# A change to a kernel

A Trainium2 kernel in raw Bass. Each change is traced through the code before it is run; then its result is given, and at the end why.

## The inputs

From the reference program:

~~~python
kernel_name = 'mk_seq_postln_d1_jaxref_r8_22b81a'
_drawn_inputs = setup_inputs
def setup_inputs(seed: int=0):
    np.random.seed(seed)
    _w = jnp.asarray
    def _L0_attn_setup():
        import jax, jax.numpy as jnp
        import numpy as np
        DIM = 512
        N_HEADS = 32
        N_KV_HEADS = 8
        HEAD_DIM = DIM // N_HEADS
        N_REP = N_HEADS // N_KV_HEADS
        ROPE_BASE = 500000.0
        B, S = (2, 256)
        def _rope_cos_sin(seq_len, head_dim):
            inv_freq = 1.0 / ROPE_BASE ** (jnp.arange(0, head_dim, 2, dtype=jnp.float32) / head_dim)
            t = jnp.arange(seq_len, dtype=jnp.float32)
            freqs = jnp.outer(t, inv_freq)
            return (jnp.cos(freqs), jnp.sin(freqs))
        def _apply_rope(x, cos, sin):
            half = x.shape[-1] // 2
            x1, x2 = (x[..., :half], x[..., half:])
            return jnp.concatenate([x1 * cos - x2 * sin, x2 * cos + x1 * sin], axis=-1)
        key = jax.random.key(seed)
        k1, k2, k3 = jax.random.split(key, 3)
        x = jax.random.normal(k1, (B, S, DIM), dtype=jnp.float32)
        qkv_out = (N_HEADS + 2 * N_KV_HEADS) * HEAD_DIM
        w_qkv = jax.random.normal(k2, (qkv_out, DIM), dtype=jnp.float32) * DIM ** (-0.5)
        w_o = jax.random.normal(k3, (DIM, DIM), dtype=jnp.float32) * DIM ** (-0.5)
        return {'x': x, 'w_qkv': w_qkv, 'w_o': w_o}
    _L0_attn_in = _L0_attn_setup()
    def _L0_ffn_setup():
        import jax, jax.numpy as jnp
        import numpy as np
        B, S, D, O, E, R = (4, 256, 512, 512, 8, 16)
        SCALING = 32.0 / 16.0
        MAX_THRESHOLD = 0.125
        key = jax.random.key(seed)
        ks = jax.random.split(key, 8)
        return {'x': jax.random.normal(ks[0], (B, S, D), jnp.float32), 'W_base': jax.random.normal(ks[1], (O, D), jnp.float32) * (1.0 / np.sqrt(D)), 'b_base': jax.random.normal(ks[2], (O,), jnp.float32) * 0.02, 'W_gate': jax.random.normal(ks[3], (E, D), jnp.float32) * (1.0 / np.sqrt(D)), 'W_thr': jax.random.normal(ks[4], (D,), jnp.float32) * (1.0 / np.sqrt(D)), 'b_thr': jax.random.normal(ks[5], (1,), jnp.float32) * 0.02, 'A_w': jax.random.normal(ks[6], (E, R, D), jnp.float32) * (1.0 / np.sqrt(D)), 'B_w': jax.random.normal(ks[7], (E, O, R), jnp.float32) * (1.0 / np.sqrt(R))}
    _L0_ffn_in = _L0_ffn_setup()
    _d = {'L0_attn_x': _L0_attn_in['x'], 'L0_attn_w_qkv': _L0_attn_in['w_qkv'], 'L0_attn_w_o': _L0_attn_in['w_o'], 'L0_ffn_W_base': _L0_ffn_in['W_base'], 'L0_ffn_b_base': _L0_ffn_in['b_base'], 'L0_ffn_W_gate': _L0_ffn_in['W_gate'], 'L0_ffn_W_thr': _L0_ffn_in['W_thr'], 'L0_ffn_b_thr': _L0_ffn_in['b_thr'], 'L0_ffn_A_w': _L0_ffn_in['A_w'], 'L0_ffn_B_w': _L0_ffn_in['B_w']}
    _x0 = _d['L0_attn_x']
    _d['L0_attn_x'] = jax.random.normal(jax.random.fold_in(jax.random.key(seed), 1), (4, 256, 512), dtype=_x0.dtype)
    del _x0
    return _d
def setup_inputs(seed=0):
    import zlib
    import numpy as np
    out = dict(_drawn_inputs(seed))
    spreads = {}
    factors = {'L0_ffn_b_base': 5.53}
    for name, (base, spread) in spreads.items():
        noise = np.random.default_rng([zlib.crc32(name.encode()), seed]).standard_normal(out[name].shape)
        drawn = base * np.exp(spread * noise) if base else spread * noise
        out[name] = jnp.asarray(drawn.astype(out[name].dtype))
    for name, factor in factors.items():
        out[name] = (out[name] * factor).astype(out[name].dtype)
    return out
~~~

## The kernel

This version passes the check below. Parts that the changes do not touch are left out, as marked.

~~~python
from contextlib import ExitStack
import math
import concourse.bass as bass
from concourse import mybir
F32 = mybir.dt.float32
F32R = mybir.dt.float32r
BF16 = mybir.dt.bfloat16
F16 = mybir.dt.float16
ALU = mybir.AluOpType
ACT = mybir.ActivationFunctionType
AX = mybir.AxisListType
P = 128
B, S, D = 4, 256, 512
NT = S // P
KC = D // P
G, R, DH = 8, 4, 16
H = G * R
QK = (R + 1) * P
QKV = QK + G * DH
E, LR = 8, 16
AG = E * LR + E + 2
EPS = 1e-5
SCALING = 2.0
MAX_THRESHOLD = 0.125
SCALE = 1.0 / math.sqrt(DH)
Q_PARTS = (0, 1, 0, 1, 2, 0)
K_PARTS = (0, 0, 1, 1, 0, 2)
ROWS = 16 * len(Q_PARTS)
PAIRS = G // 2
QUAD = 2 * DH
UNITS = B * G
PCOLS = R * S + R * P
MASKED = -1e37
WARM_UP = 56
WAIT_WARM = 44
PROBS = 3
GROUP = 2
GROUPS = G // GROUP
V_RING = 3
LAG_ST, LAG_PV = 4, 5
STEPS = UNITS + LAG_PV
PLAN = {
    0: "q12.2 |", 1: "q12.3 |", 2: "q20.0 | q20.1", 3: "q20.2 q20.3 | q21.0", 4: "q21.1 | q21.2 q21.3", 5: "q22.0 | q22.1",
    6: "q22.2 | q22.3", 7: "| q30.0", 8: "q30.1 | q30.2", 9: "q30.3 | q31.0", 10: "q31.1 | q31.2", 11: "q31.3 w00.0 | w00.1",
    12: "w00.2 | w01.0", 13: "w01.1 |", 14: "w00.3 | w01.2", 15: "w01.3 | q32.0 q32.1", 16: "| q32.2 q32.3", 17: "y00 |",
    18: "y01 a00.0 | a00.1", 19: "a00.2 a00.3 | w10.0", 20: "w10.1 | w10.2", 21: "w11.0 w11.1 | w11.2",
    22: "h00 w10.3 |", 23: "h01 w11.3 | f00.0 f00.1", 24: "f00.2 f00.3 | f01.0", 25: "y10 f01.1 f01.2 | f01.3",
    26: "y11 a10.0 | a10.1", 27: "a10.2 a10.3 | w20.0", 28: "w20.1 | w20.2", 29: "w21.0 w21.1 | w21.2",
    30: "h10 w20.3 |", 31: "h11 w21.3 | f10.0 f10.1", 32: "f10.2 f10.3 f11.0 |", 33: "y20 f11.1 f11.2 f11.3 |",
    34: "y21 a20.0 a20.1 |", 35: "a20.2 a20.3 w30.0 w30.1 |", 36: "w30.2 w31.0 w31.1 w31.2 |",
    37: "w30.3 w31.3 f20.0 f20.1 f20.2 h20 f21.0 y30 f20.3 h21 a30.0 a30.1 y31 f21.1 a30.2 a30.3 f21.2 f21.3 "
        "f30.0 f30.1 f30.2 f30.3 f31.0 f31.1 f31.2 f31.3 h30 h31 |",
}
HEAD = (("qkv", 1, 0), ("qkv", 1, 1))
EVACUATED = {0: HEAD[1:]}
SPLIT_STEP = {(1, 0): 0, (1, 1): 1, (1, 2): 2, (2, 0): 6, (2, 1): 7, (2, 2): 8, (3, 0): 14, (3, 1): 15, (3, 2): 18}
FILL_STEP = {1: 3, 2: 11, 3: 20}
CHUNK_STEP = (2, 3, 4, 5, 6, 7, 8, 9, 10, 12)
X_HIGH_STEP, X_LOW_STEP = 4, 5
KINDS = {"q": "qkv", "w": "wo", "y": "yT", "a": "adapt", "f": "ffn", "h": "hT"}
X_TOK_STEP = (11, 17, 25, 33)
def build(nc, xT, x, wqkv, wo, wb, ag, bw, bbase, bthr, tab, out):
    ctx = ExitStack()
    with ctx:
        def sb(name, shape, dt):
            return ctx.enter_context(nc.sbuf_tensor(name, shape, dt))
        def sem(name):
            return ctx.enter_context(nc.semaphore(name))
        raw = sb("raw", [P, 3 * QKV], F32)
        s_buf, y_buf = (raw[:, i * NT * D:(i + 1) * NT * D].rearrange("p (t d) -> p t d", t=NT) for i in range(2))
        h_w = raw[:, 2 * NT * D:2 * NT * D + NT * E * LR].rearrange("p (t n) -> p t n", t=NT)
        wq = sb("wq", [P, 2, KC, QKV], F32R)
        wq_hi, wq_lo = wq[:, 0, :, :], wq[:, 1, :, :]
        spare_hi = wq_hi[:, :, :].rearrange("p k n -> p (k n)")
        wo_hi, wo_lo = (sb(n, [P, KC, D], F32R) for n in ("wo_hi", "wo_lo"))
# ... lines 76 to 125 left out
        score = [ctx.enter_context(nc.psum_tensor(f"score{i}", [P, 512], F32)) for i in range(2)]
        st = [ctx.enter_context(nc.psum_tensor(f"st{i}", [P, 512], F32)) for i in range(2)]
        o_ps = ctx.enter_context(nc.psum_tensor("o_ps", [P, 512], F32))
        accs = [ctx.enter_context(nc.psum_tensor(f"acc{i}", [P, 512], F32)) for i in range(2)]
        turn_ps = ctx.enter_context(nc.psum_tensor("turn", [P, 512], F32))
# ... lines 131 to 154 left out
        def s_of(b):
            return late_s if b % 2 else s_buf
        def y_of(b):
            return late_y if b % 2 else y_buf
        def yT_of(b):
            return late_yT if b % 2 else (yT_hi, yT_lo)
        def hT_of(b):
            return late_hT if b % 2 else (hT_hi, hT_lo)
        LN, EVAC = ("wo", "ffn"), ("qkv", "wo", "ffn")
        ACC, TURN = ("qkv", "wo", "adapt", "ffn"), ("max", "yT", "hT")
        def pieces(j, late):
            found = []
            for word in PLAN.get(j, "|").split("|")[late].split():
                name, _, q = word.partition(".")
                found.append(((KINDS[name[0]], int(name[1]), int(name[2])), int(q) if q else None))
            return found
        def turns(j, late):
            now = [task for task, q in pieces(j, late) if q is None]
            if not late and j % GROUP == 0 and 0 < j <= UNITS:
                now.insert(0, ("max", (j - 1) // G, (j // GROUP - 1) % GROUPS))
            return now
        def dense_of(j):
            return [task for late in (False, True) for task, q in pieces(j, late) if q == 3]
        def evacuated(j):
            return [*EVACUATED.get(j, ()), *dense_of(j - 1)]
# ... lines 180 to 182 left out
        def nth(task, kinds):
            return sum(t[0] in kinds for t in order[:order.index(task)])
        def starts(j, late):
            found = pieces(j, late)
            return [("value", t[1], 2) if (t[0], t[2], q) == ("qkv", 2, 2) else t for t, q in found
                    if q == 0 or (t[0], t[2], q) == ("qkv", 2, 2)]
# ... lines 189 to 199 left out
        def bank(task):
            return banks[task]
        def last_user(task):
            users = [t for t in begun if banks[t] is banks[task]]
            i = users.index(task)
            return users[i - 1] if i else None
# ... lines 206 to 214 left out
        def held(n):
            if n < first_chunks:
                place = (raw[:, 0:2 * S], raw[:, 2 * S:4 * S], raw[:, 4 * S:8 * S], x_tok[:, :, :].rearrange("p t d -> p (t d)"))[n]
                return place.rearrange("p (k n) -> p k n", n=S)
            return raw[:, slot(n) * QKV:slot(n) * QKV + chunks[n][1]]
        def slot(n):
            return (n - first_chunks) % 3
        def landed(n):
            return first_in[n] if n < first_chunks else raw_in[slot(n)]
        def arrived(n):
            return 16 if n < first_chunks else 16 * ((n - first_chunks) // 3 + 1)
        def turned_pair(n):
            if n == 0 or n > 2:
                return swapped[:, :], roped_cos[:, :]
            return prob[:, n - 1, 0:2 * S], prob[:, n - 1, 2 * S:4 * S]
        chunk_step = {n: CHUNK_STEP[n - first_chunks] for n in range(first_chunks, len(chunks))}
        def copies(b):
            return 2 * len(Q_PARTS) * (b // 2 + 1) + (Q_PARTS.count(0) if b % 2 == 0 else 0)
        block = ctx.enter_context(nc.Block())
        @block.sync
        def _(sp):
            def load_chunk(n):
                if n >= first_chunks:
                    sp.wait_ge(raw_lo, max(n - 2, first_chunks))
                sp.dma_start(held(n), chunks[n][0]).then_inc(landed(n), 16)
            def load_xT(b):
                if b:
                    sp.wait_ge(xT_lo_done, b)
                sp.dma_start(xT_raw[:, :, :], xT[b]).then_inc(xT_in, 16)
# ... lines 244 to 256 left out
            def fill_first(tasks, kinds):
                heads = slice(2 * tasks[0], 2 * tasks[-1] + 2)
                for n in kinds:
                    sp.wait_ge(part_done[n], 3 if n == 2 else tasks[-1] + 1)
                    for s in range(len(Q_PARTS)):
                        if Q_PARTS[s] == n:
                            q = q_aug[0][s:ROWS:len(Q_PARTS), :, :].rearrange("p (g r) t -> p g r t", r=R)
                            sp.dma_start(q[:, :, heads, :], part[n][:, heads, :]).then_inc(aug_in[0], 16)
            def fill_max(b, k):
                n = GROUPS * b + k
                sp.wait_ge(turn_free, nth(("max", b, k), TURN) + 1)
                for c in range(2):
                    sp.dma_start(q_aug[b % 2][ROWS + c:ROWS + c + 1, GROUP * R * k:GROUP * R * (k + 1), :],
                                 m_part[c][:, :]).then_inc(max_in[n % 2], 16)
            load_xT(0)
            for n in range(first_chunks):
                load_chunk(n)
            sp.dma_start(tables[:, :, :], tab).then_inc(tab_in, 16)
            load_xT(1)
            sp.dma_start(b_row[:, :], bbase).then_inc(small_in, 16)
            sp.dma_start(b_thr[:, :], bthr).then_inc(small_in, 16)
            fill_first((0,), (0,))
            load_xT(2)
            fill_first((1,), (0,))
            sp.wait_ge(part_done[0], 3)
            for s in range(2):
                sp.dma_start(k_aug[0][s:ROWS:len(K_PARTS), :, :], part[0][:, R, :]).then_inc(aug_in[0], 16)
            fill_first((0, 1), (1,))
            fill_first((0, 1), (2,))
            sp.dma_start(k_aug[0][K_PARTS.index(2):ROWS:len(K_PARTS), :, :], part[2][:, R, :]).then_inc(aug_in[0], 16)
            def store(b, t):
                sp.wait_ge(ln_done, nth(("ffn", b, t), LN) + 1)
                sp.dma_start(out[b][:, t, :], s_of(b)[:, t, :]).then_inc(stored[t], 16)
            for j in range(STEPS):
                for n in chunk_step:
                    if chunk_step[n] == j + 1:
                        load_chunk(n)
                for b in range(B):
                    if j == X_TOK_STEP[b]:
                        if b:
                            sp.wait_ge(acc_free, nth(("wo", b - 1, 1), EVAC) + 1)
                        sp.dma_start(x_tok[:, :, :], x[b]).then_inc(x_in, 16)
                for kind, b, t in turns(j, False):
                    if kind == "max":
                        fill_max(b, t)
                if j == 2:
                    load_xT(3)
                for b in range(1, B):
                    if j == FILL_STEP[b]:
# ... lines 306 to 308 left out
                for kind, b, t in dense_of(j - 2):
                    if kind == "ffn":
                        store(b, t)
            for kind, b, t in dense_of(STEPS - 1) + dense_of(STEPS):
                if kind == "ffn" and (b, t) != (B - 1, 1):
                    store(b, t)
            sp.wait_ge(last_done, 1)
# ... lines 316 to 319 left out
        def _(pe):
            def take(task, kinds, full, free):
                n = nth(task, kinds)
                if n:
                    pe.wait_ge(free, n)
            def three(dst, a_hi, a_lo, b_hi, b_lo, first, last):
                pe.matmul(dst, a_hi, b_hi, start=first, stop=False)
                pe.matmul(dst, a_hi, b_lo, start=False, stop=False)
                return pe.matmul(dst, a_lo, b_hi, start=False, stop=last)
            def bank_free(task):
                owner = last_user(task)
                if owner is None:
                    if task in tail:
                        pe.wait_ge(score_free, 3 * UNITS)
                elif owner[0] == "adapt":
                    pe.wait_ge(h_copied, owner[1] + 1)
                elif owner[0] == "value":
# ... lines 337 to 339 left out
            def dense_quarter(task, q):
# ... lines 341 to 344 left out
                if kind == "qkv":
                    x_hi, x_lo = x_home[b]
                    if q == 0 and t == 0:
                        pe.wait_ge(xT_hi_done, b + 1)
                        pe.wait_ge(xT_lo_done, b + 1)
                    if b == 0 and (q == 0 or (t, q) == (0, 1)):
                        pe.wait_ge(raw_hi, t + 1 + (t > 0 or q > 0))
                        pe.wait_ge(raw_lo, t + 1 + (t > 0 or q > 0))
                    if t < 2:
                        tile, ks, dst = 2 * t + q // 2, (2 * (q % 2), 2 * (q % 2) + 1), acc[:, (q // 2) * S:(q // 2 + 1) * S]
# ... lines 355 to 372 left out
                elif kind == "adapt":
                    tt = q // 2
                    pe.wait_ge(turn_free, nth(("yT", b, tt), TURN) + 1)
                    for k in (2 * (q % 2), 2 * (q % 2) + 1):
                        if b == 0 and q == 0:
# ... lines 378 to 380 left out
                else:
                    if q == 0 and b == 0 and t == 0:
                        pe.wait_ge(raw_lo, first_chunks + (KC if kind == "wo" else 2 * KC + 2))
                    if kind == "wo":
                        if t == 0:
# ... lines 386 to 389 left out
                    else:
                        if q == 0:
                            pe.wait_ge(turn_free, nth(("yT", b, t), TURN) + 1)
                        last = three(acc[:, :], yT_of(b)[0][:, t, q, :], yT_of(b)[1][:, t, q, :], wb_hi[:, q, :], wb_lo[:, q, :],
                                     q == 0, False)
                    if kind == "ffn" and q == KC - 1 and b < B - 1:
                        pe.wait_ge(turn_free, nth(("hT", b, t), TURN) + 1)
                        last = three(acc[:, :], hT_of(b)[0][:, t, :], hT_of(b)[1][:, t, :], bw_hi[:, :], bw_lo[:, :], False, True)
                if q == 3 and not (kind == "ffn" and b == B - 1):
                    last.then_inc(acc_full, 1)
            def adapters(t):
                pe.wait_ge(turn_free, nth(("hT", B - 1, t), TURN) + 1)
                three(bank(("ffn", B - 1, t))[:, :], late_hT[0][:, t, :], late_hT[1][:, t, :], bw_hi[:, :], bw_lo[:, :],
                      False, True).then_inc(acc_full, 1)
            def scores(u, n):
                b, g = divmod(u, G)
                if g == 0 and n == 0:
                    pe.wait_ge(aug_in[b % 2], 16 * copies(b))
                    if b == 0:
                        pe.wait_ge(consts, 3)
                q, k = q_aug[b % 2], k_aug[b % 2]
                t, heads = ((0, (0, 1, 2, 3)), (1, (0, 1)), (1, (2, 3)))[n]
                use = 3 * u + n
                if use >= 2:
                    pe.wait_ge(score_free, use - 1)
                width = (t + 1) * P
                for i, r in enumerate(heads):
                    pe.matmul(score[use % 2][:, i * width:(i + 1) * width],
                              q[0:ROWS, R * g + r, t * P:(t + 1) * P], k[0:ROWS, g, 0:width],
                              start=True, stop=False)
                    last = pe.matmul(score[use % 2][:, (i + 1) * width - P:(i + 1) * width],
                                     ident_b[:, :], mask_b[:, :], start=False, stop=True)
                last.then_inc(score_full, 1)
            def scores_t(u, n):
                b, g = divmod(u, G)
                if g % GROUP == 0 and n == 0:
                    pair = GROUPS * b + g // GROUP
                    pe.wait_ge(max_in[pair % 2], 32 * (pair // 2 + 1))
                if u == 0 and n == 0:
                    pe.wait_ge(ones, 2)
                    pe.wait_ge(acc_free, nth(("qkv", 1, 2), EVAC) + 1)
                if u == 0 and n == 1:
                    pe.wait_ge(v_step, 1)
                use = 3 * u + n
                if use >= 2:
                    pe.wait_ge(exp_done, use - 1)
                q, k = q_aug[b % 2], k_aug[b % 2]
                if n == 2:
                    last = pe.matmul(st[use % 2][:, :], k[:, g, P:S], q[:, R * g:R * g + R, P:S], start=True, stop=True)
                else:
                    last = pe.matmul(st[use % 2][:, :], k[:, g, 0:P], q[:, R * g + 2 * n:R * g + 2 * n + 2, :],
                                     start=True, stop=True)
                last.then_inc(st_full, 1)
            def values(u):
                b, g = divmod(u, G)
                odd = g % 2
                i = u % PROBS
                pe.wait_ge(masked, 2 * u + 2)
                if g == 0:
                    pe.wait_ge(v_step, max(b + 1, 2))
                if u == 0:
                    pe.wait_ge(consts, 5)
                if not odd and u:
                    pe.wait_ge(o_read, u // 2)
                early = prob[:, i, 0:R * S].rearrange("p (r q) -> p r q", r=R)
                late = prob[:, i, R * S:PCOLS].rearrange("p (r q) -> p r q", r=R)
                for kb in range(NT):
                    for r in range(R):
                        last = pe.matmul(o_ps[QUAD * r:QUAD * (r + 1), odd * S + kb * P:(odd + 1) * S],
                                         v_one[:, b % V_RING, kb, g, :], (late if kb else early)[:, r, :],
                                         start=(not odd and kb == 0), stop=True, skip_group_check=True)
                last.then_inc(pv_done, 1)
            def max_turn(b, k):
                take(("max", b, k), TURN, turn_full, turn_free)
                pe.wait_ge(score_free, 3 * GROUP * (GROUPS * b + k + 1))
                pe.transpose(turn_ps[0:NT * GROUP * R, 0:P], neg_max[:, (GROUPS * b + k) % 2, :, :].rearrange("p h t -> p (h t)"),
                             ident[:, :]).then_inc(turn_full, 1)
            def turn_rows(task, src, ready, count):
                take(task, TURN, turn_full, turn_free)
                pe.wait_ge(ready, count)
                for k in range(KC):
                    last = pe.transpose(turn_ps[:, k * P:(k + 1) * P], src[:, k * P:(k + 1) * P], ident[:, :])
                last.then_inc(turn_full, 1)
            def turn(task):
                kind, b, t = task
                if kind == "max":
                    max_turn(b, t)
                if kind == "yT":
                    turn_rows(task, y_of(b)[:, t, :], ln_done, nth(("wo", b, t), LN) + 1)
                if kind == "hT" and (b, t) != (B - 1, 1):
                    take(task, TURN, turn_full, turn_free)
                    pe.wait_ge(hw_done, b + 1)
                    pe.transpose(turn_ps[:, 0:P], h_w[:, t, :], ident[:, :]).then_inc(turn_full, 1)
                if kind == "hT" and (b, t) == (B - 1, 1):
                    pe.transpose(turn_ps[:, P:2 * P], h_w[:, t, :], ident[:, :]).then_inc(turn_full, 1)
            def dense(j, late):
                for task, q in pieces(j, late):
                    if q is None:
                        turn(task)
                    else:
                        dense_quarter(task, q)
            pe.wait_ge(consts, 2)
            for _ in range(WARM_UP):
                pe.matmul(score[0][:, 0:P], ident_b[:, :], ident_b[:, :], start=True, stop=True)
            for i in range(3):
                for q in range(4):
                    dense_quarter(("qkv", 0, i), q)
            for task in HEAD:
                for q in range(4):
                    dense_quarter(task, q)
            for q in range(2):
                dense_quarter(("qkv", 1, 2), q)
            for _ in range(WAIT_WARM):
                pe.matmul(score[1][:, 0:P], ident_b[:, :], ident_b[:, :], start=True, stop=True)
            for j in range(STEPS):
                first, second, third = j < UNITS, 0 <= j - LAG_ST < UNITS, 0 <= j - LAG_PV < UNITS
                if second:
                    scores_t(j - LAG_ST, 0)
                    scores_t(j - LAG_ST, 1)
                if first:
                    scores(j, 0)
                    scores(j, 1)
                if second:
                    scores_t(j - LAG_ST, 2)
                if third:
                    values(j - LAG_PV)
                for task in turns(j, False):
                    if task[0] == "max":
                        turn(task)
                dense(j, False)
                if first:
                    scores(j, 2)
                dense(j, True)
            dense(STEPS, False)
            adapters(0)
            adapters(1)
        @block.scalar
        def _(act):
            def high(n):
                act.wait_ge(landed(n), arrived(n))
                _, _, hi, _, scale = chunks[n]
                act.activation(hi, held(n), ACT.Copy, scale=scale).then_inc(raw_hi, 1)
            def x_high(b):
                act.wait_ge(xT_in, 16 * (b + 1))
                if b == 2:
                    act.wait_ge(acc_full, nth(("qkv", 0, 2), ACC) + 1)
                act.activation(x_home[b][0], xT_raw[:, :, :], ACT.Copy).then_inc(xT_hi_done, 1)
            def value_copy(b):
                acc = bank(("value", b, 2))
                act.wait_ge(acc_full, nth(("qkv", b, 2), ACC) + 1)
                if b >= V_RING:
                    act.wait_ge(pv_done, G * (b - V_RING + 1))
                if b == 0:
                    act.wait_ge(consts, 5)
                act.activation(v_one[:, b % V_RING, :, :, 0:DH],
                               acc[:, :].rearrange("p (t i d) -> p t i d", t=NT, i=2)[:, :, 0, :].rearrange("p t (g d) -> p t g d", d=DH),
                               ACT.Copy).then_inc(v_high, 1)
            def qkv(b, i):
                acc = bank(("qkv", b, i))
                if (b, i) == (0, 2):
                    act.wait_ge(k_full, 1)
                else:
                    act.wait_ge(acc_full, nth(("qkv", b, i), ACC) + 1)
                n = 3 * b + i
                if n > 2:
                    act.wait_ge(rope_done, n)
                w = 2 * S if i < 2 else S
                swapped = turned_pair(n)[0]
                act.activation(swapped[0:64, 0:w], acc[64:128, 0:w], ACT.Copy).then_inc(swap_done, 1)
                act.activation(swapped[64:128, 0:w], acc[0:64, 0:w], ACT.Copy).then_inc(swap_done, 1)
                if i == 2 and b:
                    value_copy(b)
            def exps(u, n):
                i = u % PROBS
                if u >= PROBS and n == 0:
                    act.wait_ge(pv_done, u - PROBS + 1)
                use = 3 * u + n
                act.wait_ge(st_full, use + 1)
                act.activation(prob[:, i, n * 512:(n + 1) * 512], st[use % 2][:, :], ACT.Exp, scale=SCALE).then_inc(exp_done, 1)
            def attn_high(n):
                b, pair = divmod(n, PAIRS)
                act.wait_ge(attn_done, n + 1)
                if n == PAIRS:
                    act.wait_ge(acc_full, nth(("qkv", 1, 2), ACC) + 1)
                if b >= 2 and pair == 0:
                    act.wait_ge(acc_full, nth(("wo", b - 2, NT - 1), ACC) + 1)
                act.activation(aT_hi[:, b % 2, pair, :], attn[:, n % 2, :], ACT.Copy).then_inc(attn_hi, 1)
            def turned(task):
                kind, b, t = task
                act.wait_ge(turn_full, nth(task, TURN) + 1)
                if b == 0:
                    act.wait_ge(acc_full, nth(("qkv", 3, 2), ACC) + 1)
                if b >= 2:
                    act.wait_ge(acc_full, nth(("ffn", b - 2, t), ACC) + 1)
                act.activation(yT_of(b)[0][:, t, :, :].rearrange("p k q -> p (k q)"), turn_ps[:, :], ACT.Copy).then_inc(turn_hi, 1)
            def h_turned(task):
                kind, b, t = task
                act.wait_ge(turn_full, nth(task, TURN) + 1)
                if b >= 2:
                    act.wait_ge(acc_full, nth(("ffn", b - 2, t), ACC) + 1)
                act.activation(hT_of(b)[0][:, t, :], turn_ps[:, 0:P], ACT.Copy).then_inc(turn_hi, 1)
            def adapt(task):
                kind, b, t = task
                act.wait_ge(acc_full, nth(task, ACC) + 1)
                if b:
                    act.wait_ge(hw_done, b)
                act.activation(h_raw[:, :, :], bank(task)[:, :].rearrange("p (t n) -> p t n", t=NT)[:, :, 0:AG],
                               ACT.Copy).then_inc(h_copied, 1)
            def normalize(n, src, dst, t):
                act.wait_ge(rstd_done, n + 1)
                act.activation(dst, src, ACT.Identity, bias=shift[:, t:t + 1],
                               scale=rstd[:, t:t + 1]).then_inc(ln_done, 1)
            def turn(task):
                if task[0] == "yT":
                    turned(task)
                if task[0] == "hT":
                    h_turned(task)
            def gate(b):
                act.wait_ge(gate_dve, b + 1)
                if b == 0:
                    act.wait_ge(consts, 4)
                for t in range(NT):
                    act.activation(gate_e[:, t, :], h_raw[:, t, E * LR:E * LR + E], ACT.Exp, bias=neg_top[:, t:t + 1],
                                   accum_out=gate_c[:, 0, t:t + 1]).then_inc(gate_act, 1)
                act.activation(gate_c[:, 1, :], h_raw[:, :, AG - 2], ACT.Exp, scale=-1.0,
                               bias=b_thr[:, 0:1]).then_inc(gate_act, 1)
            def tiles_of(i):
                return slice(2 * i, min(2 * i + 2, R + 1))
            def split_first(b, i):
                act.wait_ge(rope_done, 3 * b + i + 1)
                if b:
                    act.wait_ge(aug_in[(b - 1) % 2], 16 * copies(b - 1))
                act.activation(part[0][:, tiles_of(i), :], qk[:, tiles_of(i), :], ACT.Copy).then_inc(part_done[0], 1)
            def split_second(b, i):
                act.wait_ge(rest_done, 3 * b + i + 1)
                act.activation(part[1][:, tiles_of(i), :], qk[:, tiles_of(i), :], ACT.Copy).then_inc(part_done[1], 1)
# ... lines 626 to 645 left out
            def layer_norm(task):
                kind, b, t = task
                if kind == "wo":
                    normalize(nth(task, LN), s_of(b)[:, t, :], y_of(b)[:, t, :], t)
                if kind == "ffn":
                    normalize(nth(task, LN), y_of(b)[:, t, :], s_of(b)[:, t, :], t)
            def last_h_turned():
                act.wait_ge(turn_full, nth(("hT", B - 1, 1), TURN) + 1)
                act.activation(late_hT[0][:, :, :].rearrange("p t q -> p (t q)"), turn_ps[:, 0:2 * P], ACT.Copy).then_inc(turn_hi, 2)
            for j in range(STEPS):
# ... lines 656 to 708 left out
        def _(dve):
            links = [0]
            def link(ins):
                links[0] += 1
                ins.then_inc(dve_chain, 1)
                dve.wait_ge(dve_chain, links[0])
            def low(n):
                dve.wait_ge(raw_hi, n + 1)
                _, _, hi, lo, scale = chunks[n]
                dve.scalar_tensor_tensor(lo, held(n), scale, hi.bitcast(F32), ALU.mult,
                                         ALU.subtract).then_inc(raw_lo, 1)
            def x_low(b):
                dve.wait_ge(xT_hi_done, b + 1)
                dve.tensor_tensor(x_home[b][1], xT_raw[:, :, :], x_home[b][0].bitcast(F32),
                                  ALU.subtract).then_inc(xT_lo_done, 1)
            def qkv(b, i):
                n = 3 * b + i
                acc = bank(("qkv", b, i))
                if n == 2:
                    dve.wait_ge(k_full, 1)
                else:
                    dve.wait_ge(acc_full, nth(("qkv", b, i), ACC) + 1)
                if n == 0:
                    dve.wait_ge(tab_in, 16)
                if n > 2:
                    dve.wait_ge(rope_done, n)
                roped_cos = turned_pair(n)[1]
                dve.wait_ge(swap_done, 2 * n + 2)
                tiles = 2 if i < 2 else 1
                cos = tables[:, 0:1, :].broadcast_to([P, tiles, S])
                ins = dve.tensor_tensor(roped_cos[:, 0:tiles * S].rearrange("p (i t) -> p i t", i=tiles),
                                        acc[:, 0:tiles * S].rearrange("p (i t) -> p i t", i=tiles), cos, ALU.mult)
                ins.then_inc(acc_free, 1)
            def value_sum(b):
                acc = bank(("value", b, 2))
                dve.wait_ge(v_high, b + 1)
                parts = acc[:, :].rearrange("p (t i d) -> p t i d", t=NT, i=2)
                v = v_one[:, b % V_RING, :, :, 0:DH]
                dve.tensor_tensor(v, parts[:, :, 1, :].rearrange("p t (g d) -> p t g d", d=DH), v, ALU.add).then_inc(v_step, 1)
# ... lines 748 to 759 left out
            def max_parts(b, k):
                n = GROUPS * b + k
                dve.wait_ge(turn_full, nth(("max", b, k), TURN) + 1)
                if n:
                    dve.wait_ge(max_in[(n - 1) % 2], 32 * ((n - 1) // 2 + 1))
                src = turn_ps[0:NT * GROUP * R, 0:P]
                link(dve.tensor_copy(m_part[0][:, :], src))
                dve.tensor_tensor(m_part[1][:, :], src, m_part[0][:, :], ALU.subtract).then_inc(turn_free, 1)
            def normalize(n):
                dve.wait_ge(pv_done, 2 * n + 2)
                dve.transpose(o_turn[:, :, :, :].rearrange("p o k c -> p (o k c)"), o_ps[:, :]).then_inc(o_read, 1)
                dve.wait_ge(o_read, n + 1)
                link(dve.reciprocal(o_inv[:, :, :], o_turn[:, :, :, DH]))
                o_norm = o_turn[:, 0, :, :]
                link(dve.tensor_tensor(o_norm.rearrange("p k (o d) -> p k o d", o=2), o_turn[:, :, :, 0:DH].rearrange("p o k d -> p k o d"),
                                       o_inv[:, :, :].rearrange("p o k -> p k o").unsqueeze(3).broadcast_to(
                                           [P, S // QUAD, 2, DH]), ALU.mult))
                if n >= 2:
                    dve.wait_ge(attn_lo, n - 1)
                dve.transpose(attn[:, n % 2, :], o_norm.rearrange("p k c -> p (k c)")).then_inc(attn_done, 1)
            def turned(task):
                kind, b, t = task
                dve.wait_ge(turn_hi, nth(task, ("yT", "hT")) + 1)
                if kind == "hT":
                    hi, lo, src = hT_of(b)[0][:, t, :], hT_of(b)[1][:, t, :], turn_ps[:, 0:P]
                else:
                    hi, lo = (x_[:, t, :, :].rearrange("p k q -> p (k q)") for x_ in yT_of(b))
                    src = turn_ps[:, :]
                dve.tensor_tensor(lo, src, hi.bitcast(F32), ALU.subtract).then_inc(turn_free, 1)
# ... lines 789 to 802 left out
            def moments(task):
                kind, b, t = task
                dve.wait_ge(acc_free, nth(task, EVAC) + 1)
                link(dve.bn_stats(stats[:, t, :], (s_of(b) if kind == "wo" else y_of(b))[:, t, :]))
                dve.bn_aggr(mean_var[:, t, :], stats[:, t, :]).then_inc(stat_done, 1)
            def chained(ins):
                links[0] += 1
                ins.then_inc(dve_chain, 1)
            def after_chained():
                dve.wait_ge(dve_chain, links[0])
            wide = [P, NT, E]
            def gate_top(b):
                dve.wait_ge(h_copied, b + 1)
                dve.tensor_reduce(neg_top[:, :], h_raw[:, :, E * LR:E * LR + E], AX.X, ALU.max,
                                  negate=True).then_inc(gate_dve, 1)
            def gate_one(b):
                dve.wait_ge(gate_act, 3 * (b + 1))
                chained(dve.tensor_scalar(gate_c[:, 1, :], gate_c[:, 1, :], 1.0, None, ALU.add))
            def gate_inverse(b):
                after_chained()
                link(dve.reciprocal(gate_r[:, :, :], gate_c[:, :, :]))
                dve.tensor_scalar(gate_t[:, :], gate_r[:, 1, :], MAX_THRESHOLD, None, ALU.mult)
                chained(dve.tensor_tensor(gate_w[:, :, :], gate_e[:, :, :],
                                          gate_r[:, 0, :].unsqueeze(2).broadcast_to(wide), ALU.mult))
            def gate_threshold(b):
                after_chained()
                link(dve.tensor_tensor(gate_w[:, :, :], gate_w[:, :, :],
                                       gate_t[:, :].unsqueeze(2).broadcast_to(wide), ALU.subtract))
                chained(dve.tensor_scalar(gate_w[:, :, :], gate_w[:, :, :], 0.0, None, ALU.max))
            def gate_sum(b):
                after_chained()
                link(dve.tensor_reduce(w_sum[:, :], gate_w[:, :, :], AX.X, ALU.add))
                chained(dve.scalar_tensor_tensor(w_sum[:, :], w_sum[:, :], 0.0, w_sum[:, :], ALU.is_equal, ALU.add))
            def gate_weights(b):
# ... lines 837 to 840 left out
                if b:
                    dve.wait_ge(turn_full, nth(("hT", b - 1, NT - 1), TURN) + 1)
                for t in range(NT):
                    ins = dve.tensor_tensor(h_w[:, t, :].rearrange("p (e r) -> p e r", e=E),
# ... lines 845 to 847 left out
            def turn(task):
                if task[0] == "max":
                    max_parts(task[1], task[2])
                else:
                    turned(task)
            def rotate(n):
                tiles = 1 if n == 2 else 2
                sin = tables[:, 1:2, :].broadcast_to([P, tiles, S])
                swapped = turned_pair(n)[0]
                swap = swapped[:, 0:tiles * S].rearrange("p (i t) -> p i t", i=tiles)
                chained(dve.tensor_tensor(swap, swap, sin, ALU.mult))
            def rotate_add(n):
                i = n % 3
                tiles = 1 if i == 2 else 2
                swapped, roped_cos = turned_pair(n)
                if n == 3:
                    dve.wait_ge(part_done[2], 3)
                after_chained()
                dve.tensor_tensor(qk[:, 2 * i:2 * i + tiles, :].rearrange("p i t -> p (i t)"), roped_cos[:, 0:tiles * S],
                                  swapped[:, 0:tiles * S], ALU.add).then_inc(rope_done, 1)
            def split_first(i):
                c = slice(2 * i, min(2 * i + 2, R + 1))
                dve.wait_ge(part_done[0], i + 1)
                dve.tensor_tensor(qk[:, c, :], qk[:, c, :], part[0][:, c, :], ALU.subtract).then_inc(rest_done, 1)
            def split_second(i):
                c = slice(2 * i, min(2 * i + 2, R + 1))
                dve.wait_ge(part_done[1], i + 1)
                dve.wait_ge(rest_done, i + 1)
                dve.tensor_tensor(part[2][:, c, :], qk[:, c, :], part[1][:, c, :], ALU.subtract).then_inc(part_done[2], 1)
# ... lines 877 to 883 left out
            rotate_add(0)
            x_low(1)
            qkv(0, 1)
            rotate(1)
# ... lines 888 to 899 left out
            def statistics(task):
                residual(task)
                moments(task)
            def last_h_low():
                dve.wait_ge(turn_hi, nth(("hT", B - 1, 1), ("yT", "hT")) + 1)
                hi, lo = (x_[:, :, :].rearrange("p t q -> p (t q)") for x_ in late_hT)
                dve.tensor_tensor(lo, turn_ps[:, 0:2 * P], hi.bitcast(F32), ALU.subtract).then_inc(turn_free, 2)
            def variance(task):
                n, t = nth(task, LN), task[2]
                dve.wait_ge(stat_done, n + 1)
                dve.tensor_scalar(var_eps[:, t:t + 1], mean_var[:, t, 1:2], EPS, 0.0, ALU.add, ALU.add).then_inc(var_done, 1)
            def last_normalize(task):
                kind, b, t = task
                dve.wait_ge(rstd_done, nth(task, LN) + 1)
                for c in (slice(0, S), slice(S, D)):
                    dve.tensor_scalar(s_of(b)[:, t, c], y_of(b)[:, t, c], mean_var[:, t, 0:1], rstd[:, t:t + 1], ALU.subtract,
                                      ALU.mult).then_inc(last_done, 1)
            for j in range(STEPS):
                first = j < UNITS
                gates = [b for kind, b, t in dense_of(j - 1) if kind == "adapt"]
                if first:
                    maximum(j, 0)
                    maximum(j, 1)
                for task in turns(j, False):
                    if task[0] == "max":
                        turn(task)
                if j >= UNITS and (j - LAG_PV) % 2 and j < STEPS - 1:
                    normalize((j - LAG_PV) // 2)
                for b in gates:
                    gate_top(b)
                for task in dense_of(j - 1):
                    if task[0] in LN:
                        statistics(task)
                for task in turns(j, False):
                    if task[0] == "hT":
                        turn(task)
                if first:
                    maximum(j, 2)
                for task in turns(j, False):
                    if task[0] == "yT":
                        turn(task)
                for task in evacuated(j):
                    if task[0] == "qkv":
                        qkv(task[1], task[2])
                    if task[0] == "qkv" and task[2] == 2:
                        value_sum(task[1])
                for b in gates:
                    gate_one(b)
                    gate_inverse(b)
                    gate_threshold(b)
                for n in chunk_step:
                    if chunk_step[n] == j - 1:
                        low(n)
                if j == X_LOW_STEP:
                    x_low(3)
                if 0 <= j - LAG_PV < UNITS and (j - LAG_PV) % 2 and (j < UNITS or j == STEPS - 1):
                    normalize((j - LAG_PV) // 2)
                for kind, b, t in dense_of(j - 2):
                    if kind == "adapt":
                        gate_sum(b)
                        gate_weights(b)
            b = B - 1
            gate_sum(b - 1)
            gate_weights(b - 1)
            statistics(("wo", b, 0))
            turn(("hT", b - 1, 0))
            statistics(("wo", b, 1))
            turn(("yT", b, 0))
            turn(("hT", b - 1, 1))
            turn(("yT", b, 1))
            statistics(("ffn", b - 1, 0))
            gate_top(b)
            gate_one(b)
# ... lines 973 to 975 left out
            gate_weights(b)
            statistics(("ffn", b - 1, 1))
            last_h_low()
            statistics(("ffn", b, 0))
            statistics(("ffn", b, 1))
            variance(("ffn", b, 1))
            last_normalize(("ffn", b, 1))
        @block.gpsimd
        def _(pool):
            links = [0]
            def link(ins):
                links[0] += 1
                ins.then_inc(pool_chain, 1)
                pool.wait_ge(pool_chain, links[0])
# ... lines 990 to 1001 left out
            def qkv(b, i):
                n = 3 * b + i
                tiles = 2 if i < 2 else 1
                w = tiles * S
                pool.wait_ge(swap_done, 2 * n + 2)
                sin = tables[:, 1:2, :].broadcast_to([P, tiles, S])
                swap = swapped[:, 0:w].rearrange("p (i t) -> p i t", i=tiles)
                link(pool.tensor_tensor(swap, swap, sin, ALU.mult))
                pool.wait_ge(acc_free, nth(("qkv", b, i), EVAC) + 1)
                if i == 0:
                    pool.wait_ge(part_done[2], 3 * b)
                pool.tensor_tensor(qk[:, 2 * i:2 * i + tiles, :].rearrange("p i t -> p (i t)"), roped_cos[:, 0:w],
                                   swapped[:, 0:w], ALU.add).then_inc(rope_done, 1)
            def split_first(b, i):
                c = slice(2 * i, min(2 * i + 2, R + 1))
                pool.wait_ge(part_done[0], 3 * b + i + 1)
                pool.tensor_tensor(qk[:, c, :], qk[:, c, :], part[0][:, c, :],
                                   ALU.subtract).then_inc(rest_done, 1)
            def x_low(b):
                pool.wait_ge(xT_hi_done, b + 1)
                pool.tensor_tensor(x_home[b][1], xT_raw[:, :, :], x_home[b][0].bitcast(F32),
                                   ALU.subtract).then_inc(xT_lo_done, 1)
            def split_second(b, i):
                c = slice(2 * i, min(2 * i + 2, R + 1))
                pool.wait_ge(part_done[1], 3 * b + i + 1)
                pool.wait_ge(rest_done, 3 * b + i + 1)
                pool.tensor_tensor(part[2][:, c, :], qk[:, c, :], part[1][:, c, :], ALU.subtract).then_inc(part_done[2], 1)
            def mask(u):
                i = u % PROBS
                for c, width in ((0, S), (R * S, P)):
                    pool.wait_ge(exp_done, 3 * u + (3 if c else 2))
                    v = prob[:, i, c:c + R * width].rearrange("p (r q) -> p r q", r=R)[:, :, 0:P]
                    pool.affine_select(out=v, in_=v, compare_op=ALU.is_ge, fill=0.0, base=0,
                                       pattern=[[0, R], [1, P]], channel_multiplier=-1).then_inc(masked, 1)
            def attn_low(n):
                b, pair = divmod(n, PAIRS)
                pool.wait_ge(attn_hi, n + 1)
                pool.tensor_tensor(aT_lo[:, b % 2, pair, :], attn[:, n % 2, :], aT_hi[:, b % 2, pair, :].bitcast(F32),
                                   ALU.subtract).then_inc(attn_lo, 1)
            def inverse_deviation(n, t):
                pool.wait_ge(stat_done, n + 1)
                link(pool.tensor_scalar(var_eps[:, t:t + 1], mean_var[:, t, 1:2], EPS, 0.0, ALU.add, ALU.add))
                link(pool.tensor_tensor(rstd[:, t:t + 1], var_eps[:, t:t + 1], half[:, t:t + 1], ALU.pow))
                pool.tensor_scalar(shift[:, t:t + 1], mean_var[:, t, 0:1], rstd[:, t:t + 1], -1.0, ALU.mult,
                                   ALU.mult).then_inc(rstd_done, 1)
            def add_bias(b, t):
                pool.wait_ge(ln_done, nth(("wo", b, t), LN) + 1)
                pool.tensor_tensor(s_of(b)[:, t, :], y_of(b)[:, t, :], b_row[:, :], ALU.add).then_inc(yb_done, 1)
            for j in range(STEPS):
                if 0 <= j - LAG_ST < UNITS:
                    mask(j - LAG_ST)
                if j < STEPS - 1 and 0 <= j - LAG_PV - 1 and (j - LAG_PV - 1) % 2:
                    attn_low((j - LAG_PV - 1) // 2)
                for kind, b, t in dense_of(j - 3):
                    if kind == "wo":
                        add_bias(b, t)
                for kind, b, t in evacuated(j):
                    if kind == "qkv":
                        qkv(b, t)
                if j == 1:
                    x_low(2)
                for b in range(1, B):
                    for i in range(3):
                        if SPLIT_STEP[b, i] == j - 1:
                            split_second(b, i)
                for b in range(1, B):
                    for i in range(3):
                        if SPLIT_STEP[b, i] == j:
                            split_first(b, i)
                for task in dense_of(j - 1):
                    if task[0] in LN:
                        inverse_deviation(nth(task, LN), task[2])
                if j == STEPS - 1:
                    attn_low((j - LAG_PV) // 2)
            b = B - 1
            for t in range(NT):
                inverse_deviation(nth(("wo", b, t), LN), t)
            add_bias(b, 0)
            inverse_deviation(nth(("ffn", b - 1, 0), LN), 0)
            add_bias(b, 1)
            inverse_deviation(nth(("ffn", b - 1, 1), LN), 1)
            inverse_deviation(nth(("ffn", b, 0), LN), 0)
            pool.wait_ge(var_done, 1)
            pool.tensor_tensor(rstd[:, 1:2], var_eps[:, 1:2], half[:, 1:2], ALU.pow).then_inc(rstd_done, 1)
def kernel(L0_attn_x, L0_attn_w_qkv, L0_attn_w_o, L0_ffn_W_base, L0_ffn_b_base, L0_ffn_W_gate, L0_ffn_W_thr,
# ... lines 1087 to 1096 left out
    def chunked(w):
        return np.ascontiguousarray(w.T.reshape(KC, P, w.shape[0]).transpose(1, 0, 2))
# ... lines 1099 to 1109 left out
    arrays = {
        "xT": np.ascontiguousarray(x.reshape(B, S, KC, P).transpose(0, 3, 2, 1)),
        "x": np.ascontiguousarray(x),
        "wqkv": chunked(np.asarray(L0_attn_w_qkv)[cols]),
        "wo": chunked(np.asarray(L0_attn_w_o)[:, rows]),
        "wb": chunked(np.asarray(L0_ffn_W_base)),
        "ag": chunked(adapter).reshape(P, KC * AG),
# ... lines 1117 to 1122 left out
    aps = {n: nc.dram_tensor(f"in_{n}", a.shape, mybir.dt.from_np(a.dtype), kind="ExternalInput").ap()
           for n, a in arrays.items()}
    out = nc.dram_tensor("out", (B, S, D), F32, kind="ExternalOutput").ap()
# ... lines 1126 to 1131 left out
~~~

## The check

Each version is built for the chip and then run in the instruction-level simulator with its race detector on. The run must end, and the outputs must be finite and agree with the reference within bounds. A version can fail by a data race, a semaphore race, a deadlock, NaN or inf, wrong values, a read of memory that it has not written, or a refusal by the build. The simulator fills memory that was never written with NaN and refuses most reads of bytes that still belong to an earlier tile. The race detector takes semaphore waits and drains, with what follows from them, as order. Queue order serves between TensorE's matmuls and transposes, except in the row-tile case below; on another engine it does not order a compute instruction's write after an earlier compute instruction's read, whatever the distance. It also counts as data races, when nothing orders them, two engines on one PSUM bank and 32-partition quadrant, reads included; two matmuls from different row tiles of one tiling mode into one bank and quadrant; and two Pool instructions in which different Q7 cores both read or both write the same 16 partitions, the cores being counted from each operand's start partition. A wait on an engine's compute instruction covers its earlier compute instructions. Most reads of SBUF or PSUM bytes last written under another tensor's name are refused, padding included.

## Change 1, to the kernel above

~~~diff
--- before.py
+++ after.py
@@ -32,7 +32,7 @@
 PCOLS = R * S + R * P
 MASKED = -1e37
 WARM_UP = 56
-WAIT_WARM = 44
+WAIT_WARM = 50
 PROBS = 3
 GROUP = 2
 GROUPS = G // GROUP
@@ -41,15 +41,15 @@
 STEPS = UNITS + LAG_PV
 PLAN = {
     0: "q12.2 |", 1: "q12.3 |", 2: "q20.0 | q20.1", 3: "q20.2 q20.3 | q21.0", 4: "q21.1 | q21.2 q21.3", 5: "q22.0 | q22.1",
-    6: "q22.2 | q22.3", 7: "| q30.0", 8: "q30.1 | q30.2", 9: "q30.3 | q31.0", 10: "q31.1 | q31.2", 11: "q31.3 w00.0 | w00.1",
-    12: "w00.2 | w01.0", 13: "w01.1 |", 14: "w00.3 | w01.2", 15: "w01.3 | q32.0 q32.1", 16: "| q32.2 q32.3", 17: "y00 |",
-    18: "y01 a00.0 | a00.1", 19: "a00.2 a00.3 | w10.0", 20: "w10.1 | w10.2", 21: "w11.0 w11.1 | w11.2",
-    22: "h00 w10.3 |", 23: "h01 w11.3 | f00.0 f00.1", 24: "f00.2 f00.3 | f01.0", 25: "y10 f01.1 f01.2 | f01.3",
-    26: "y11 a10.0 | a10.1", 27: "a10.2 a10.3 | w20.0", 28: "w20.1 | w20.2", 29: "w21.0 w21.1 | w21.2",
-    30: "h10 w20.3 |", 31: "h11 w21.3 | f10.0 f10.1", 32: "f10.2 f10.3 f11.0 |", 33: "y20 f11.1 f11.2 f11.3 |",
+    6: "q22.2 | q22.3", 7: "|", 8: "q30.0 | q30.1", 9: "q30.2 q30.3 | q31.0", 10: "q31.1 | q31.2", 11: "q31.3 w00.0 | w00.1",
+    12: "w00.2 |", 13: "w01.0 | w01.1", 14: "w00.3 | w01.2", 15: "w01.3 | q32.0 q32.1", 16: "| q32.2", 17: "q32.3 y00 |",
+    18: "y01 | a00.0 a00.1", 19: "a00.2 a00.3 | w10.0", 20: "w10.1 | w10.2", 21: "w11.0 w11.1 | w11.2",
+    22: "w10.3 h00 |", 23: "w11.3 h01 | f00.0 f00.1", 24: "f00.2 f00.3 | f01.0", 25: "y10 f01.1 f01.2 | f01.3",
+    26: "a10.0 y11 | a10.1", 27: "a10.2 a10.3 | w20.0", 28: "w20.1 | w20.2", 29: "w21.0 w21.1 | w21.2",
+    30: "w20.3 h10 |", 31: "w21.3 h11 | f10.0 f10.1", 32: "f10.2 f10.3 |", 33: "y20 f11.0 f11.1 f11.2 f11.3 |",
     34: "y21 a20.0 a20.1 |", 35: "a20.2 a20.3 w30.0 w30.1 |", 36: "w30.2 w31.0 w31.1 w31.2 |",
-    37: "w30.3 w31.3 f20.0 f20.1 f20.2 h20 f21.0 y30 f20.3 h21 a30.0 a30.1 y31 f21.1 a30.2 a30.3 f21.2 f21.3 "
-        "f30.0 f30.1 f30.2 f30.3 f31.0 f31.1 f31.2 f31.3 h30 h31 |",
+    37: "f20.0 w30.3 w31.3 f20.1 f20.2 h20 f21.0 y30 f20.3 h21 a30.0 a30.1 y31 f21.1 a30.2 a30.3 f21.2 f21.3 "
+        "f30.0 f30.1 f30.2 f30.3 f31.0 f31.1 h30 h31 f31.2 m30 f31.3 m31 |",
 }
 HEAD = (("qkv", 1, 0), ("qkv", 1, 1))
 EVACUATED = {0: HEAD[1:]}
@@ -57,7 +57,7 @@
 FILL_STEP = {1: 3, 2: 11, 3: 20}
 CHUNK_STEP = (2, 3, 4, 5, 6, 7, 8, 9, 10, 12)
 X_HIGH_STEP, X_LOW_STEP = 4, 5
-KINDS = {"q": "qkv", "w": "wo", "y": "yT", "a": "adapt", "f": "ffn", "h": "hT"}
+KINDS = {"q": "qkv", "w": "wo", "y": "yT", "a": "adapt", "f": "ffn", "h": "hT", "m": "moe"}
 X_TOK_STEP = (11, 17, 25, 33)
 def build(nc, xT, x, wqkv, wo, wb, ag, bw, bbase, bthr, tab, out):
     ctx = ExitStack()
@@ -276,7 +276,6 @@
             sp.dma_start(b_row[:, :], bbase).then_inc(small_in, 16)
             sp.dma_start(b_thr[:, :], bthr).then_inc(small_in, 16)
             fill_first((0,), (0,))
-            load_xT(2)
             fill_first((1,), (0,))
             sp.wait_ge(part_done[0], 3)
             for s in range(2):
@@ -284,6 +283,7 @@
             fill_first((0, 1), (1,))
             fill_first((0, 1), (2,))
             sp.dma_start(k_aug[0][K_PARTS.index(2):ROWS:len(K_PARTS), :, :], part[2][:, R, :]).then_inc(aug_in[0], 16)
+            load_xT(2)
             def store(b, t):
                 sp.wait_ge(ln_done, nth(("ffn", b, t), LN) + 1)
                 sp.dma_start(out[b][:, t, :], s_of(b)[:, t, :]).then_inc(stored[t], 16)
@@ -476,6 +476,8 @@
                     max_turn(b, t)
                 if kind == "yT":
                     turn_rows(task, y_of(b)[:, t, :], ln_done, nth(("wo", b, t), LN) + 1)
+                if kind == "moe":
+                    adapters(t)
                 if kind == "hT" and (b, t) != (B - 1, 1):
                     take(task, TURN, turn_full, turn_free)
                     pe.wait_ge(hw_done, b + 1)
@@ -509,10 +511,12 @@
                 if first:
                     scores(j, 0)
                     scores(j, 1)
-                if second:
+                if second and first:
                     scores_t(j - LAG_ST, 2)
                 if third:
                     values(j - LAG_PV)
+                if second and not first:
+                    scores_t(j - LAG_ST, 2)
                 for task in turns(j, False):
                     if task[0] == "max":
                         turn(task)
@@ -521,8 +525,6 @@
                     scores(j, 2)
                 dense(j, True)
             dense(STEPS, False)
-            adapters(0)
-            adapters(1)
         @block.scalar
         def _(act):
             def high(n):
@@ -943,6 +945,8 @@
                         qkv(task[1], task[2])
                     if task[0] == "qkv" and task[2] == 2:
                         value_sum(task[1])
+                if j == STEPS - 1:
+                    normalize((j - LAG_PV) // 2)
                 for b in gates:
                     gate_one(b)
                     gate_inverse(b)
@@ -952,7 +956,7 @@
                         low(n)
                 if j == X_LOW_STEP:
                     x_low(3)
-                if 0 <= j - LAG_PV < UNITS and (j - LAG_PV) % 2 and (j < UNITS or j == STEPS - 1):
+                if 0 <= j - LAG_PV < UNITS and (j - LAG_PV) % 2 and j < UNITS:
                     normalize((j - LAG_PV) // 2)
                 for kind, b, t in dense_of(j - 2):
                     if kind == "adapt":
@@ -1055,11 +1059,11 @@
                 for kind, b, t in dense_of(j - 3):
                     if kind == "wo":
                         add_bias(b, t)
+                if j == 1:
+                    x_low(2)
                 for kind, b, t in evacuated(j):
                     if kind == "qkv":
                         qkv(b, t)
-                if j == 1:
-                    x_low(2)
                 for b in range(1, B):
                     for i in range(3):
                         if SPLIT_STEP[b, i] == j - 1:
~~~

### Trace

1. Hunks in order.
   - WAIT_WARM goes from 44 to 50 (bank `score[1]`).
   - PLAN: q30, w01, q32.3, a00.0, f11.0 and f20.0 move, several turns swap with a neighbour, and m30/m31 appear.
   - KINDS gains "m" → "moe".
   - SP: `load_xT(2)` moves behind the first fills (`xT_raw`, `xT_in`).
   - PE `turn` calls `adapters(t)` for "moe" (`acc_full`, `turn_free`).
   - PE: `scores_t(.,2)` goes after `values` once j ≥ 32.
   - PE: the two trailing `adapters` calls are removed.
   - DVE: `normalize(15)` at j=36 moves ahead of `gate_one`.
   - Pool: `x_low(2)` moves ahead of the evacuations of step 1.

2. Warm-up. Six more matmuls write `score[1][:, 0:P]` from `ident_b`, under the existing `consts` wait. The first real user of `score[1]` is a later TensorE matmul with start=True. Nobody reads the bank before `score_full`. Harmless.

3. Does "moe" disturb counts or banks? "m30" parses to ("moe",3,0) with q None. `nth` sums only the kinds asked for. ACC, TURN, LN and EVAC do not name "moe". `starts` takes q == 0 only, so `begun` gets no entry. `turns(37, ...)` is used by no engine loop, since the loops end at j=36, and `dense(STEPS, False)` walks PLAN[37]. The construction of `order` is left out, but relative positions within each kind stay the same.

4. Order of `acc_full` at the end. For ffn at b=3 the quarter q=3 does not increment, and `adapters` does. The new PE order is f30.3, f31.0, f31.1, h30, h31, f31.2, m30, f31.3, m31. So m30 gives the increment for ("ffn",3,0) and m31 the one for ("ffn",3,1), in `nth` order. f31.3 precedes m31, and m31 carries `stop`. m30 waits for `turn_free` of h30. `last_h_low` gives it 2 at once, after `last_h_turned` sees `turn_full` of h31, and h31 is issued before m30. DVE's calls before `last_h_low` need a30, f20.3 and f21.3, all earlier on PE. `late_hT` is complete for both t. This closes.

5. Is f20.0 before w30.3 a deadlock? It would be if f20 lay in w30's bank. The printed part of `bank_free` says that a tail task with no earlier user waits `score_free, 3 * UNITS`, so tail tasks open the score banks. f20 is the first task begun in step 37. The bank assignment is left out; if f20 takes a score bank, the wait for 96 is met by DVE's maxima of u=31. yT(2,0) was turned in step 33. The printed lines show no cycle.

6. Begun order elsewhere. Old and new both give q30, q31, w00, w01, q32, value, a00, w10, and later f10, f11, a20. Hence banks and `last_user` stay. Completion order also stays: q30 (9), q31 (11), w00 (14), w01 (15), q32 (now 17), a00 (19). `acc_free` is incremented by DVE in that same order.

7. Middle trip, q32.3 in step 17. q32.3 stands before y00. ACT's `turned` for b=0 waits for `acc_full` of ("qkv",3,2), and that matmul is issued earlier on PE, so step 17 does not stall and any x_home reuse stays guarded.
   - Step 18: `evacuated(18)` holds q32. a00.0 moved to the late half, so PE issues `scores(18,2)` before waiting for a bank that q32 or its value holds.
   - DVE does `maximum(18,2)`, `turned(y01)`, `qkv(3,2)`, `value_sum(3)`, so that wait can be met.

8. Does SPLIT_STEP (3,2)=18 still fit? Pool does `qkv(3,2)` at j=18 and only afterwards `split_first(3,2)`. ACT's `split_first` waits `rope_done` 12, which needs DVE's `qkv(3,2)`, itself behind DVE's `turned(y01)`. That needs ACT's turn of y01. If ACT's split stood ahead of its y01 turn or its swaps in one step, this would lock. ACT's loop body is left out. (1,2) is also evacuated and split in one step (2), so swaps do precede the split; its place relative to turns and exps stays unseen. `split_second` comes at 19 and the fill at 20, before u=24. `value_copy(3)` waits `pv_done` 8, met at j=12.

9. Swapped turns. h00 after w10.3 (22): `hw_done` 1 comes from DVE j=21, and w10.3 needs pair 3 of b=1 (u=15), normalized at j=20 with its low part at 21. The same holds for h01, h10 and h11. a10.0 before y11 uses only tt=0 and waits for y10's `turn_free`, given in DVE step 25. f11.0 in 33 follows y20, whose `ln_done` stems from w20 (30). w01.0 and w01.1 in 13 read pairs already normalized, and bank release only gets earlier.

10. `load_xT(2)`. It now waits behind `part_done[2]` ≥ 3 on SP. Could ACT sit in `x_high(2)` before finishing batch 0's second split? Then `xT_in` 48 would never come. The place of that call is left out. `x_high(2)` waits for ("qkv",0,2), and Pool's partner call is in j=1, which suggests a place after the batch 0 splits. `xT_raw` reuse is still guarded by `xT_lo_done` ≥ 2. `load_xT(3)` stays later on SP at j=2, in order.

11. Pool `x_low(2)`. `evacuated(1)` = EVACUATED.get(1) plus dense_of(0), both empty, so the swap changes no instruction order there.

12. PE `values` before `scores_t(.,2)` for j ≥ 32. `values(j-5)` needs `masked`, from exps of u=j-5, whose matmuls were all issued in step j-1. `scores_t(u,2)` writes st[(3u+2)%2] after `exp_done` ≥ 3u+1. `values` does not need the delayed matmul. `o_read` for even u comes from `normalize(u/2-1)`, one step earlier. No cycle.

13. DVE `normalize(15)` at j=36. The early clause excludes STEPS-1 and the old clause now needs j < UNITS, so it runs once. It needs `pv_done` 32 (values(31), PE step 36 before dense) and `attn_lo` ≥ 14, given in Pool step 33. gates=[2], since a20.3 is in 35: `gate_top(2)` precedes it, so ACT's gate is not held. `link` raises the same running count, and `after_chained` waits on the later total. `o_turn`, `o_inv` and `attn` are separate from the gate buffers.

14. Weighing. Every counted semaphore keeps its order and each moved task keeps its data waits. The riskiest new access is m30's read of `late_hT`, closed by the `turn_free` wait in `adapters`. The remaining doubt is deadlock through ACT's unseen order in step 18, the unseen place of `x_high(2)`, or f20's bank. The forecast is a pass, with deadlock as the alternative.

Verdict before the run: it passes the check (chance of passing: 77 in 100).

### Result

The version passed the check. It also gave the right result on a Trainium2 chip.

## Why change 1 passed

A near version deadlocked:

~~~text
DeadlockException: Deadlock detected!
simulate(): machine quiescent with 8 timeline(s) still parked — deadlock:
  Core 0: DVE waits for PE, PE waits for DVE.
  Core 0: DVE is stuck at I-3151 (TensorReduce, kernel.py:759): score_full (Sem135) is 56 and must be >= 57. PE I-1340 (Matmult, kernel.py:420) would add 1, but comes 15 instructions after I-1322, where PE is stuck; 39 more instructions would add to it.
  Core 0: PE is stuck at I-1322 (EventSemaphore, just before kernel.py:326): acc_free (Sem118) is 13 and must be >= 14. DVE I-3157 (TensorTensor, kernel.py:741) would add 1, but comes 3 instructions after I-3151, where DVE is stuck; 14 more instructions would add to it.
[cut]
~~~

From that version to this one:

~~~diff
--- before.py
+++ after.py
@@ -44,5 +44,5 @@
     6: "q22.2 | q22.3", 7: "|", 8: "q30.0 | q30.1", 9: "q30.2 q30.3 | q31.0", 10: "q31.1 | q31.2", 11: "q31.3 w00.0 | w00.1",
     12: "w00.2 |", 13: "w01.0 | w01.1", 14: "w00.3 | w01.2", 15: "w01.3 | q32.0 q32.1", 16: "| q32.2", 17: "q32.3 y00 |",
-    18: "a00.0 y01 | a00.1", 19: "a00.2 a00.3 | w10.0", 20: "w10.1 | w10.2", 21: "w11.0 w11.1 | w11.2",
+    18: "y01 | a00.0 a00.1", 19: "a00.2 a00.3 | w10.0", 20: "w10.1 | w10.2", 21: "w11.0 w11.1 | w11.2",
     22: "w10.3 h00 |", 23: "w11.3 h01 | f00.0 f00.1", 24: "f00.2 f00.3 | f01.0", 25: "y10 f01.1 f01.2 | f01.3",
     26: "a10.0 y11 | a10.1", 27: "a10.2 a10.3 | w20.0", 28: "w20.1 | w20.2", 29: "w21.0 w21.1 | w21.2",
~~~

The tightest place is step 18 of `PLAN`. The change moves `q32.3` from the late half of step 16 to step 17, so `evacuated(18)` now holds ("qkv",3,2). DVE's `qkv(3,2)` therefore runs in step 18, behind `maximum(18,2)`. That maximum needs `score_full` of 3·18+3 = 57, from `scores(18, 2)`, which PE issues only after `dense(j, False)`.

The near version had `18: "a00.0 y01 | a00.1"`. With `a00.0` in the early half, PE stopped before its first matmul on `acc_free` 13, needing 14. Before ("qkv",3,2) stand thirteen EVAC tasks: eleven qkv, w00 and w01. The 14th increment is thus that task's own, from DVE's `ins.then_inc(acc_free, 1)`. DVE was stuck on `score_full` 56, needing 57. Each engine's queue held the instruction the other needed. That the PE wait comes from `bank_free` is likely, since its acc branch is left out.

The passing version has `18: "y01 | a00.0 a00.1"`. PE issues y01's turn and `scores(18,2)` first, then waits. DVE can do the maximum, `turned(y01)` and `qkv(3,2)`. The original kernel could keep `a00.0` early because `q32.3` ended step 16 and was evacuated in step 17. The deciding rule, in-order issue on each engine against counted waits, comes from the code and the message.

The trace in hindsight. Step 7 decided it: it put `scores(18,2)` before the bank wait of a00.0 and listed DVE's order `maximum(18,2)`, `turned(y01)`, `qkv(3,2)`, exactly the cycle the near version closes. Its counts hold on recount, as do 96 in step 5, 48 in step 10, `pv_done` 8 in step 8 and `attn_lo` 14 in step 13. One sentence of step 3 is false: `starts` does not take q == 0 only, since it also takes quarter 2 of a ("qkv", b, 2) task, as ("value", b, 2). A "moe" piece has q None, so it still gets no entry and the conclusion of the step stands. Steps 3, 5, 8 and 10 touched left-out lines: the construction of `order`, the bank for f20, ACT's loop order in step 18, and the place of `x_high(2)`. The pass settles that none of these deadlocks here; the trace itself could not close them from print.

To carry over. When a fixed plan moves the last quarter of a task later, recompute the step in which its bank is evacuated, and check that no matmul needing that bank is issued ahead of a score matmul that the evacuating engine must consume first.
